# A change to a kernel

A Trainium2 kernel in raw Bass for eight cores. Each change is traced through the code before it is run; then its result is given, and at the end why.

## The inputs

From the reference program:

~~~python
kernel_name = 'mk_conv_seq_d1_conv_nchw256_8d740e'
_drawn_inputs = setup_inputs
def setup_inputs(seed: int = 0):
    np.random.seed(seed)
    _w = jnp.asarray
    def _rec_inputs():
        import jax
        import jax.numpy as jnp
        _gk = jax.random.key(seed)
        x = -0.0002091 + 1 * jax.random.normal(jax.random.fold_in(_gk, 1), (32, 256, 56, 56), jnp.float32)
        return x
    x = _rec_inputs()
    def _L0_conv_setup():
        import jax, jax.numpy as jnp
        import numpy as np
        B, C, H, W = (32, 256, 56, 56)
        WS = 7
        NH = 4
        DH = 64
        CMID = 256
        EPS = 1e-05
        def _depthwise(x, w):
            return jax.lax.conv_general_dilated(x, w, window_strides=(1, 1), padding='SAME', feature_group_count=x.shape[1], dimension_numbers=('NCHW', 'OIHW', 'NCHW'))
        key = jax.random.key(seed)
        ks = jax.random.split(key, 12)
        return {'x': jax.random.normal(ks[0], (B, C, H, W), jnp.float32), 'bn_gamma': jnp.ones((C,), jnp.float32), 'bn_beta': jnp.zeros((C,), jnp.float32), 'bn_mean': jnp.zeros((C,), jnp.float32), 'bn_var': jnp.ones((C,), jnp.float32), 'w_qk': jax.random.normal(ks[1], (2 * C, C), jnp.float32) * 0.05, 'w_v': jax.random.normal(ks[2], (CMID, C), jnp.float32) * 0.05, 'w_conv3': jax.random.normal(ks[3], (CMID, 1, 3, 3), jnp.float32) * 0.1, 'w_conv5': jax.random.normal(ks[4], (CMID, 1, 5, 5), jnp.float32) * 0.1, 'w_conv7': jax.random.normal(ks[5], (CMID, 1, 7, 7), jnp.float32) * 0.1, 'attn_w': jax.random.uniform(ks[6], (1, CMID, 1, 1), jnp.float32), 'c3_w': jax.random.uniform(ks[7], (1, CMID, 1, 1), jnp.float32), 'c5_w': jax.random.uniform(ks[8], (1, CMID, 1, 1), jnp.float32), 'c7_w': jax.random.uniform(ks[9], (1, CMID, 1, 1), jnp.float32), 'w_proj': jax.random.normal(ks[10], (C, CMID), jnp.float32) * 0.05}
    _L0_conv_all = _L0_conv_setup()
    _L0_conv_in = {k: v for k, v in _L0_conv_all.items() if k in ('bn_gamma', 'bn_beta', 'bn_mean', 'bn_var', 'w_qk', 'w_v', 'w_conv3', 'w_conv5', 'w_conv7', 'attn_w', 'c3_w', 'c5_w', 'c7_w', 'w_proj', )}
    del _L0_conv_all
    return {
        "x": x,
        "L0_conv_bn_gamma": _L0_conv_in["bn_gamma"],
        "L0_conv_bn_beta": _L0_conv_in["bn_beta"],
        "L0_conv_bn_mean": _L0_conv_in["bn_mean"],
        "L0_conv_bn_var": _L0_conv_in["bn_var"],
        "L0_conv_w_qk": _L0_conv_in["w_qk"],
        "L0_conv_w_v": _L0_conv_in["w_v"],
        "L0_conv_w_conv3": _L0_conv_in["w_conv3"],
        "L0_conv_w_conv5": _L0_conv_in["w_conv5"],
        "L0_conv_w_conv7": _L0_conv_in["w_conv7"],
        "L0_conv_attn_w": _L0_conv_in["attn_w"],
        "L0_conv_c3_w": _L0_conv_in["c3_w"],
        "L0_conv_c5_w": _L0_conv_in["c5_w"],
        "L0_conv_c7_w": _L0_conv_in["c7_w"],
        "L0_conv_w_proj": _L0_conv_in["w_proj"],
    }
def setup_inputs(seed=0):
    import zlib
    import numpy as np
    out = dict(_drawn_inputs(seed))
    spreads = {'L0_conv_bn_gamma': (1.0, 0.2),
     'L0_conv_bn_beta': (0.0, 0.1),
     'L0_conv_bn_mean': (0.0, 0.1),
     'L0_conv_bn_var': (1.0, 0.2)}
    factors = {}
    for name, (base, spread) in spreads.items():
        noise = np.random.default_rng([zlib.crc32(name.encode()), seed]).standard_normal(out[name].shape)
        drawn = base * np.exp(spread * noise) if base else spread * noise
        out[name] = jnp.asarray(drawn.astype(out[name].dtype))
    for name, factor in factors.items():
        out[name] = (out[name] * factor).astype(out[name].dtype)
    return out
~~~

## The kernel

This version passes the check below. Parts that the changes do not touch are left out, as marked.

~~~python
from contextlib import ExitStack
import concourse.bass as bass
from concourse import mybir
ALU = mybir.AluOpType
ACT = mybir.ActivationFunctionType
F32 = mybir.dt.float32
F16 = mybir.dt.float16
AX_X = mybir.AxisListType.X
NCORES = 8
P = 128
WS = 7
T = WS * WS
DH = 64
EPS = 1e-5
def window_attention_block(nc, x, w_qk_t, w_v_t, w_proj_t, bn, attn_w, conv7, conv5, conv3, conv_w, out):
    B, C, HW = x.shape
    H = W = 56
    N1, N2 = H // WS, W // WS
    KC = C // P
    ROW = N2 * T
    PAD = ROW + DH - T
    PAIRS = N2 // 2
    CP = P
    T2 = 2 * T
    BANK = 512
    WB = BANK // P
    NW = N1 * N2
    CB = BANK // NW
    CSTEPS = CP // (2 * CB)
    YW = 4
    SCALE = float(DH) ** -0.5
    G2 = 13
    UP = 64.0
# ... lines 34 to 39 stand in the diff
    with ctx:
        def sb(name, shape, dt=F32):
            return ctx.enter_context(nc.sbuf_tensor(name, shape, dt))
        def sem(name):
            return ctx.enter_context(nc.semaphore(name))
# ... lines 45 to 51 stand in the diff
        xf = sb("xf", [P, KC, ROW])
        xn = sb("xn", [P, 2, 2, KC, N2, DH], F16)
        q = sb("q", [P, 2, KC, PAD], F16)
        k = sb("k", [P, 2, KC, ROW], F16)
        kd_flat = sb("kd", [P, 2 * KC * 2 * ROW], F16)
        vc = sb("vc", [P, NW * CP])
        O = sb("O", [P, 2, N1, ROW])
# ... lines 59 to 65 stand in the diff
        rs = sb("rs", [P, 2, N2])
        wqk = sb("wqk", [P, 2, KC, 2 * C], F16)
        wv = sb("wv", [P, 2, KC, 2, CP], F16)
        wp = sb("wp", [P, 2, 2, C], F16)
        ident = sb("ident", [P, P])
        zero = sb("zero", [P, 1])
        bnp = sb("bnp", [P, 4, KC])
        bna = sb("bna", [P, 5, KC])
# ... lines 74 to 84 stand in the diff
        weff_flat = xc_flat[0:T, NS:NS + NF].rearrange("p (u c) -> p u c", u=2)
        weff = xc_flat[0:T, NS:NS + NF].rearrange("p (u o e d) -> p u o e d", u=2, o=KC, e=2)
        stage, used = O[:].rearrange("p e r t -> p (e r t)"), [0]
        def staged(n, parts=P):
            used[0] += n
            return stage[0:parts, used[0] - n:used[0]]
        NQ, NV = KC * 2 * C, KC * 2 * CP
        w_in = staged(NQ + NV + 2 * C)
        w7 = staged(KC * T).rearrange("p (o a b) -> p o a b", a=WS, b=WS)
        w5 = staged(KC * 25).rearrange("p (o a b) -> p o a b", a=5, b=5)
        w3 = staged(KC * 9).rearrange("p (o a b) -> p o a b", a=3, b=3)
        shift_f32 = staged(WS * G2 * WS, T).rearrange("p (c a b) -> p c a b", a=G2, b=WS)
        bn_loaded = sem("bn_loaded")
        loads = sem("const_loads")
        wqk_loaded = sem("wqk_loaded")
        wv_loaded = sem("wv_loaded")
        wp_loaded = sem("wp_loaded")
        pads_zero = sem("pads_zero")
        pool_chain = sem("pool_chain")
        ident_ready = sem("ident_ready")
        shift_drawn = sem("shift_drawn")
        shift_ready = sem("shift_ready")
        chain = sem("dve_chain")
        var_ready = sem("var_ready")
        aw_ready = sem("aw_ready")
        root_ready = sem("root_ready")
        bn_ready = sem("bn_ready")
        weff_ready = sem("weff_ready")
        taps_zero = sem("taps_cleared")
        weff_t_done = sem("weff_transposed")
        weff_hi = sem("weff_hi")
        weff_lo = sem("weff_lo")
        taps_done = sem("taps_in_psum")
        taps_hi = sem("taps_hi")
        taps_lo = sem("taps_lo")
        wqk_hi = sem("wqk_hi")
        wqk_lo = sem("wqk_lo")
        weights_hi = sem("weights_hi")
# ... lines 123 to 125 left out
        x_loaded = sem("x_loaded")
        stored = sem("stored")
        xf_ready = sem("xf_ready")
# ... lines 129 to 132 left out
        qk_lo = sem("qk_lo")
# ... lines 134 to 136 left out
        v_lo = sem("v_lo")
        s_done = sem("s_done")
        max_ready = sem("max_ready")
        s_read = sem("s_read")
        exp_ready = sem("exp_ready")
        sum_ready = sem("sum_ready")
        rec_ready = sem("rec_ready")
        p_ready = sem("p_ready")
# ... lines 145 to 151 stand in the diff
        conv_read = sem("conv_read")
        conv_read_b = sem("conv_second_read")
        ct_done = sem("ct_done")
        xcs_ready = sem("xcs_ready")
# ... lines 156 to 159 left out
        res_done = sem("res_done")
        R1, R2, R4 = N1, 2 * N1, 4 * N1
# ... lines 162 to 166 left out
        x_v = x.rearrange("b (k p) n -> b p k n", p=P)
        out_v = out.rearrange("b (k p) n -> b p k n", p=P)
        def rows_of(t, lo, hi):
            return t.rearrange("p (a i w) -> p a i w", a=WS, i=N1)[:, :, lo:hi]
        PIECES = 8
        def piece(t, c):
            n = HW * KC // PIECES
            kc, at = divmod(c * n, HW)
# ... lines 175 to 178 left out
        def tokens(t):
            return t.rearrange("p (j t) -> p j t", t=T)
        Pw = Pn[:, :, :, :, 0:T].rearrange("p (b r) o e k -> p b (r o e) k", b=2)
        S = ps[:, SB:SB + 2, 0:ROW].rearrange("p b (g k) -> p b g k", k=T)
        vq = vc[:].bitcast(F16).rearrange("p (u x c y) -> p u x c y", u=2, x=NW // YW, y=YW)
        conv = vc[0:T2].rearrange("p (h x c y) -> p h x c y", h=2, x=NW // YW, y=YW // 2)
        tap_cols = taps[:, 0:2 * CP * T2].rearrange("p (u c k) -> p u c k", u=2, c=CP)
        taps_f32 = taps[:].bitcast(F32)
        TAP_WORDS = (2 * CP * T2 + P - T2) // 2
# ... lines 188 to 194 stand in the diff
            n = slice((1 - half) * C, (2 - half) * C)
            return wqk[:, u, :, n], w_in[:, 0:NQ].rearrange("p (k n) -> p k n", k=KC)[:, :, n]
        def window(n):
# ... lines 198 to 205 stand in the diff
            return vq[:, u, x, ob * DH:(ob + 1) * DH, y]
        def pt_source(b):
            return ps[:, OB + b].rearrange("p (g q) -> p g q", q=DH)[:, :, 0:T]
        def conv_part(s, b):
            cps = slice((2 * s + b) * CB, (2 * s + b + 1) * CB)
            return conv[:, :, :, cps], ps[0:T2, CONVB[s] + b].rearrange("p (n h x y) -> p h x n y", n=CB, h=2, y=YW // 2)
# ... lines 212 to 224 stand in the diff
        def _(sp):
            def load(n, pieces):
                for c in pieces:
                    sp.dma_start(piece(xb[:, n % 2], c), piece(x_v[n], c)).then_inc(x_loaded, 16)
            def store(n, pieces):
                for c in pieces:
                    sp.dma_start(piece(out_v[n], c), piece(xb[:, n % 2], c)).then_inc(stored, 16)
            sp.dma_start(bnp[:], bn).then_inc(bn_loaded, 16)
# ... lines 233 to 273 stand in the diff
                    sp.wait_ge(res_done, B * R2 + 2 * (hi - 1) + kc + 1)
                    sp.dma_start(rows_of(out_v[last][:, kc], lo, hi),
                                 rows_of(xb[:, last % 2, kc], lo, hi)).then_inc(stored, 16)
            sp.wait_ge(stored, (last * PIECES + KC * (len(cuts) - 1)) * 16)
        @block.gpsimd
        def _(pool):
            nc.gpsimd.memset(zero[:], 0.0).then_inc(pads_zero, 1)
            nc.gpsimd.memset(ident[:], 0.0).then_inc(pool_chain, 1)
            nc.gpsimd.memset(ones[:], 1.0).then_inc(pool_chain, 1)
            nc.gpsimd.memset(shift_f32, 0.0).then_inc(pool_chain, 1)
            pool.wait_ge(pool_chain, 3)
            nc.gpsimd.affine_select(out=ident[:], in_=ident[:], compare_op=ALU.not_equal, fill=1.0, base=0,
                                    pattern=[[-1, P]], channel_multiplier=1).then_inc(ident_ready, 1)
            nc.gpsimd.memset(xn[:].rearrange("p u b k j t -> p (u b k j) t")[:, :, T:], 0.0).then_inc(pads_zero, 1)
            nc.gpsimd.memset(q[:].rearrange("p u o t -> p (u o) t")[:, :, ROW:], 0.0).then_inc(pads_zero, 1)
            nc.gpsimd.memset(kd_flat[:].bitcast(F32), 0.0).then_inc(pads_zero, 1)
            nc.gpsimd.memset(Pn[:].rearrange("p r o e k -> p (r o e) k")[:, :, T:], 0.0).then_inc(pads_zero, 1)
# ... lines 291 to 302 left out
            def split_xn(i, r):
                if r >= 2:
                    pool.wait_ge(v_done, i * R2 + 2 * (r - 1))
                    pool.wait_ge(qk_done, i * R4 + 4 * (r - 1))
                pool.wait_ge(xf_ready, KC * (i * R1 + r + 1))
                whole = xf[:].rearrange("p k (j t) -> p k j t", t=T)
                high, low = (xn[:, u, r % 2, :, :, 0:T] for u in range(2))
                nc.gpsimd.tensor_tensor(high, whole, ones[:].unsqueeze(2).unsqueeze(3).broadcast_to([P, KC, N2, T]),
                                        ALU.mult).then_inc(xn_hi, 1)
                pool.wait_ge(xn_hi, i * R1 + r)
                nc.gpsimd.tensor_tensor(low, whole, high, ALU.subtract).then_inc(xn_lo, 1)
            def normalise_p(i, r):
                for b in range(2):
                    pool.wait_ge(rec_ready, i * R2 + 2 * r + b + 1)
                    nc.gpsimd.tensor_tensor(Pw[:, b], Pw[:, b], rs[:, b].unsqueeze(2).broadcast_to([P, N2, T]),
                                            ALU.mult).then_inc(p_ready, 1)
            def xc_low(i, r):
                for b in range(2 if r < xc_pool(i) else 1):
                    t = slice(b * WB * T, (b + 1) * WB * T)
                    pool.wait_ge(xc_hi, i * R2 + 2 * r + b + 1)
# ... lines 323 to 329 stand in the diff
                ahead = i + 1 < B
                for r in range(1, N1):
                    normalise_p(i, r)
                    if ahead or r + 2 < N1:
# ... lines 334 to 336 left out
                if ahead:
                    normalise_p(i, N1)
                    split_xn(i, N1 + 2)
        @block.tensor
# ... lines 341 to 348 stand in the diff
                pe.wait_ge(shift_ready, 1)
                pe.wait_ge(weff_lo, 1)
# ... lines 351 to 363 stand in the diff
                m.then_inc(taps_done, 1)
# ... lines 365 to 376 stand in the diff
            def project_v(i, r, b):
# ... lines 378 to 398 stand in the diff
                b, s = p // 2, (p % 2 * KC + ob) * T2
                if r and g % N2 == 0:
                    pe.wait_ge(s_read, i * R2 + 2 * (r - 1) + b + 1)
                for n, (u, v) in enumerate(PASSES):
# ... lines 403 to 406 left out
            def all_scores(i, r):
                scores_start(i, r)
                for g in range(2 * N2):
                    scores(i, r, g)
# ... lines 411 to 419 stand in the diff
                        for ob in range(KC):
                            s = ((p % 2) * KC + ob) * P
                            m = nc.tensor.transpose(ps[:, OB + b, s:s + P],
# ... lines 423 to 436 stand in the diff
                if s == 0 and b == 0:
                    pe.wait_ge(v_lo, (i + 1) * R2)
                before = max((n for n in range(s) if CONVB[n] == first), default=None)
                if before is not None:
# ... lines 441 to 448 stand in the diff
                    cp = (2 * s + b) * CB + n8
                    for n, (u, v) in enumerate(PASSES):
                        at = (u * CP + cp) * T2
                        to = ps[:, first + b, n8 * NW:(n8 + 1) * NW].rearrange("p (h x y) -> p x h y", h=2, y=YW // 2)
# ... lines 453 to 455 left out
            def convolve(i, steps):
                for s in steps:
                    for b in range(2):
                        convolve_bank(i, s, b)
            def transpose_conv(i, r):
                if r == 0:
                    pe.wait_ge(conv_read, (i + 1) * CSTEPS)
                    pe.wait_ge(conv_read_b, (i + 1) * CSTEPS)
# ... lines 464 to 471 left out
            def project_out(i, r):
# ... lines 473 to 478 left out
                for ob in range(KC):
                    if r:
                        pe.wait_ge(res_done, (i + 1) * R2 + 2 * (r - 1) + ob + 1)
                    elif i + 1 < B:
                        pe.wait_ge(v_lo, (i + 1) * R2 + ob + 1)
# ... lines 484 to 489 left out
            pe.wait_ge(ident_ready, 1)
            pe.wait_ge(bn_ready, 1)
            for _ in range(WARM_UP):
                nc.tensor.transpose(ps[:, OB, 0:P], ident[:], ident[:])
            pe.wait_ge(pads_zero, 5)
            for half in range(2):
# ... lines 496 to 532 stand in the diff
                if ahead:
                    project_v(i, N1, 1)
                transpose_conv(i, 1)
                if ahead:
# ... lines 537 to 542 left out
                            scores(i, N1, g)
                    project_out(i, r)
        @block.scalar
        def _(act):
# ... lines 547 to 552 stand in the diff
            def normalise(i, r, halves=range(KC)):
                image = i + r // N1
                if image == 0 and r == 0:
                    act.wait_ge(x_first, 16 * KC)
                elif image == 0 and r == 1:
                    act.wait_ge(x_second, 16 * KC)
                elif image == 0 and r == 4:
                    act.wait_ge(x_loaded, 16 * KC)
                elif r == N1:
                    act.wait_ge(x_loaded, (KC + image * PIECES) * 16)
                if r:
                    act.wait_ge(xn_lo, i * R1 + r)
                for kc in halves:
                    nc.scalar.activation(
                        xf[:, kc].rearrange("p (j a b) -> p j a b", a=WS, b=WS),
                        pixels(xb[:, image % 2, kc], r % N1), ACT.Identity,
                        bias=bna[:, 3, kc:kc + 1], scale=bna[:, 2, kc:kc + 1]).then_inc(xf_ready, 1)
            def qk_high(i, r, groups):
                if r and 0 in groups:
                    act.wait_ge(s_done, i * R2 + 2 * r)
                for g in groups:
                    act.wait_ge(qk_done, i * R4 + 4 * r + g + 1)
                    nc.scalar.mul(*qk_parts(0, g), 1.0 / UP).then_inc(qk_hi, 1)
            def v_high(i, r, banks=range(2)):
                for b in banks:
                    if r == N1 and b == 0:
                        act.wait_ge(ct_done, i * R2 + 2)
                    act.wait_ge(v_done, i * R2 + 2 * r + b + 1)
                    for dst, src in v_parts(0, r, b):
                        m = nc.scalar.mul(dst, src, 1.0 / UP)
                    m.then_inc(v_hi, 1)
            def exponentials(i, r, halves=range(2)):
                for b in halves:
                    act.wait_ge(s_read, i * R2 + 2 * r + b + 1)
                    nc.scalar.activation(Pw[:, b], Pw[:, b], ACT.Exp, scale=SCALE).then_inc(exp_ready, 1)
            def pt_high(i, r, banks):
                for b in banks:
                    act.wait_ge(pt_done, i * R2 + 2 * r + b + 1)
# ... lines 591 to 602 stand in the diff
                act.wait_ge(conv_done, i * C2 + 2 * s + 1)
                nc.scalar.mul(*conv_part(s, 0), 1.0 / (UP * UP_OUT)).then_inc(conv_read, 1)
            def xc_high(i, r):
                if r >= 2:
                    act.wait_ge(proj_done, i * R2 + 2 * (r - 1))
                for b in range(2):
                    act.wait_ge(xcs_ready, i * R2 + 2 * r + b + 1)
                    t = slice(b * WB * T, (b + 1) * WB * T)
# ... lines 611 to 620 stand in the diff
                nc.scalar.mul(*wqk_half(half, 0), UP).then_inc(wqk_hi, 1)
            act.wait_ge(wv_loaded, 16)
            nc.scalar.mul(wv[:, 0].rearrange("p k e n -> p (k e n)"), w_in[:, NQ:NQ + NV], UP).then_inc(weights_hi, 1)
            act.wait_ge(pads_zero, 5)
# ... lines 625 to 666 stand in the diff
                for s in range(2, CSTEPS):
                    read_conv(i, s)
                if ahead:
                    v_high(i, N1, (0,))
# ... lines 671 to 680 left out
        def _(dve):
            steps = [0]
            def then(ins):
                steps[0] += 1
                ins.then_inc(chain, 1)
                dve.wait_ge(chain, steps[0])
# ... lines 687 to 702 left out
            def low(dst, whole, scale, high):
                return nc.vector.scalar_tensor_tensor(out=dst, in0=whole, scalar=scale, in1=high, op0=ALU.mult,
                                                      op1=ALU.subtract)
            def weights_low(n):
                w, cols, up = ((wv, slice(NQ, NQ + NV), UP), (wp, slice(NQ + NV, NQ + NV + 2 * C), UP_OUT))[n]
                dve.wait_ge(weights_hi, n + 1)
                names = "abc"[:len(w.shape) - 2]
                flat = f"p {' '.join(names)} -> p ({' '.join(names)})"
# ... lines 711 to 719 stand in the diff
                dve.wait_ge(wqk_hi, half + 1)
                high, w = wqk_half(half, 0)
                low(wqk_half(half, 1)[0], w, UP, high).then_inc(wqk_lo, 1)
            nc.vector.memset(sm[:], 0.0).then_inc(res_done, R2)
            def qk_low(i, r, groups):
                for g in groups:
                    dve.wait_ge(qk_hi, i * R4 + 4 * r + g + 1)
                    low(*qk_parts(1, g), 1.0 / UP, qk_parts(0, g)[0]).then_inc(qk_lo, 1)
            def v_low(i, r, banks=range(2)):
                for b in banks:
                    dve.wait_ge(v_hi, i * R2 + 2 * r + b + 1)
                    for (dst, src), (high, _) in zip(v_parts(1, r, b), v_parts(0, r, b)):
                        m = low(dst, src, 1.0 / UP, high)
                    m.then_inc(v_lo, 1)
# ... lines 734 to 753 left out
            def read_conv(i, s):
# ... lines 755 to 757 left out
                dst, src = conv_part(s, 1)
                nc.vector.tensor_scalar(dst, src, 1.0 / (UP * UP_OUT), None, ALU.mult).then_inc(conv_read_b, 1)
            def combine(i, r):
                if r == 0:
                    dve.wait_ge(o_read, (i + 1) * R2)
                for b in range(2):
                    dve.wait_ge(ct_done, i * R2 + 2 * r + b + 1)
                    t = slice(b * WB * T, (b + 1) * WB * T)
                    o = O[:, :, r, t].rearrange("p e (j q) -> p e j q", q=T)
                    nc.vector.tensor_tensor(
                        o, ps[:, CTB[r % 2] + b, 0:WB * T2].rearrange("p (j e q) -> p e j q", j=WB, e=2), o,
                        ALU.add).then_inc(xcs_ready, 1)
            def xc_low(i, r):
                t = slice(WB * T, 2 * WB * T)
                dve.wait_ge(xc_hi, i * R2 + 2 * r + 2)
                nc.vector.tensor_tensor(xc[:, 1, r % 2, :, t], O[:, :, r, t], xc[:, 0, r % 2, :, t],
                                        ALU.subtract).then_inc(xc_lo_b, 1)
            def residual(i, r):
                for ob in range(KC):
                    dve.wait_ge(proj_done, i * R2 + 2 * r + ob + 1)
                    px = pixels(xb[:, i % 2, ob], r)
# ... lines 779 to 794 stand in the diff
                    mid = w7[:, ob, o:o + m, o:o + m]
# ... lines 796 to 837 stand in the diff
                combine(i, 0)
                if ahead:
                    v_low(i, N1, (0,))
                if xc_pool(i) == 0:
# ... lines 842 to 855 left out
def kernel(x, L0_conv_bn_gamma, L0_conv_bn_beta, L0_conv_bn_mean, L0_conv_bn_var, L0_conv_w_qk, L0_conv_w_v,
# ... lines 857 to 862 left out
    B, C, H, W = x.shape
    KC = C // P
# ... lines 865 to 893 left out
~~~

## The check

Each version is built for the chip and then run in the instruction-level simulator with its race detector on. The run must end, and the outputs must be finite and agree with the reference within bounds. A version can fail by a data race, a semaphore race, a deadlock, NaN or inf, wrong values, a read of memory that it has not written, or a refusal by the build. The simulator fills memory that was never written with NaN and refuses most reads of bytes that still belong to an earlier tile. The race detector takes semaphore waits and drains, with what follows from them, as order. Queue order serves between TensorE's matmuls and transposes, except in the row-tile case below; on another engine it does not order a compute instruction's write after an earlier compute instruction's read, whatever the distance. It also counts as data races, when nothing orders them, two engines on one PSUM bank and 32-partition quadrant, reads included; two matmuls from different row tiles of one tiling mode into one bank and quadrant; and two Pool instructions in which different Q7 cores both read or both write the same 16 partitions, the cores being counted from each operand's start partition. A wait on an engine's compute instruction covers its earlier compute instructions. Most reads of SBUF or PSUM bytes last written under another tensor's name are refused, padding included.

## Change 1, to the kernel above

~~~diff
--- before.py
+++ after.py
@@ -34,6 +34,7 @@
     UP_OUT = 8.0
     PASSES = ((0, 0), (0, 1), (1, 0))
     NP = len(PASSES)
+    QUARTERS = ((0, 0), (1, 1), (0, 1), (1, 0))
     TAP_GROUPS = -(-T // WB)
     WARM_UP = 15
     ctx = ExitStack()
@@ -45,7 +46,7 @@
         ps = ctx.enter_context(nc.psum_tensor("ps", [P, 8, BANK], F32))
         QKB, VB, SB, OB = 0, 2, 4, 6
         QK_ORDER = (2, 3, 0, 1)
-        CONVB = (VB, SB, QKB, VB, SB, OB, SB, QKB)
+        CONVB = (QKB, SB, VB, QKB, SB, VB, OB, SB)
         CTB = (OB, QKB)
         LAST_V = max(n for n, bank in enumerate(CONVB) if bank == VB)
         xb = sb("xb", [P, 2, KC, HW])
@@ -59,7 +60,6 @@
         taps = sb("taps", [P, 2 * CP * T2 + P - T2], F16)
         Pn = sb("Pn", [P, PAIRS, KC, 2, DH])
         pt = sb("pt", [P, 2, 2, ROW], F16)
-        PT_flat = sb("PT", [P, 2 * 2 * 2 * ROW], F16)
         xc_flat = sb("xc", [P, 2 * 2 * 2 * ROW], F16)
         mx = sb("mx", [P, 2, N2])
         sm = sb("sm", [P, 2, N2])
@@ -74,11 +74,10 @@
         consts = sb("consts", [P, 2, KC])
         aw = sb("aw", [P, 2])
         ones = sb("ones", [P, 1])
+        warm = sb("warm", [P, 1])
         cw = sb("cw", [P, 3, KC])
         kd = kd_flat[:].rearrange("p (u o e w t) -> p u o e w t", u=2, o=KC, e=2, t=T)
         kd_rows = kd_flat[:].rearrange("p (u o e t) -> p u o e t", u=2, o=KC, e=2)
-        PT = PT_flat[:].rearrange("p (u e r o w q) -> p u e r o w q", u=2, e=2, r=PAIRS, o=KC, w=2)
-        PT_rows = PT_flat[:].rearrange("p (u e b q) -> p u e b q", u=2, e=2, b=2)
         xc = xc_flat[:].rearrange("p (u r e t) -> p u r e t", u=2, r=2, e=2)
         NS, NF = WS * G2 * WS, 2 * C
         shift = xc_flat[0:T, 0:NS].rearrange("p (c a b) -> p c a b", a=G2, b=WS)
@@ -145,7 +144,6 @@
         pt_done = sem("pt_done")
         pt_hi = sem("pt_hi")
         pt_lo = sem("pt_lo")
-        p_spread = sem("p_spread")
         pv_done = sem("pv_done")
         o_read = sem("o_read")
         conv_done = sem("conv_done")
@@ -188,7 +186,7 @@
         DVE_CLEARS, ACT_CLEARS = TAP_WORDS // 8, TAP_WORDS // 8
         CLEAR = TAP_WORDS // 16
         def qk_parts(u, g):
-            src = ps[:, QKB + g % 2, 0:ROW]
+            src = ps[:, (QKB, QKB + 1, VB, VB + 1)[g], 0:ROW]
             h = QK_ORDER[g]
             return (q[:, u, h, 0:ROW] if h < KC else k[:, u, h - KC]), src
         def wqk_half(half, u):
@@ -198,8 +196,9 @@
             return divmod(n, YW)
         def v_parts(u, r, b):
             x0 = (r % N1 * N2 + b * WB) // YW
+            bank = (VB if r == N1 else QKB) + b
             return [(vq[:, u, x0 + x],
-                     ps[:, VB + b, x * YW * CP:(x + 1) * YW * CP].rearrange("p (y c) -> p c y", y=YW))
+                     ps[:, bank, x * YW * CP:(x + 1) * YW * CP].rearrange("p (y c) -> p c y", y=YW))
                     for x in range(WB // YW)]
         def v_head(u, n, ob):
             x, y = window(n)
@@ -212,13 +211,12 @@
         def tap_part(g, u, e):
             n = min(WB, T - g * WB)
             return (tap_cols[DH * e:DH * e + T, u, :, T * e + g * WB:T * e + g * WB + n],
-                    ps[DH * e:DH * e + T, OB + u, 0:n * P].rearrange("p (k c) -> p c k", k=n))
-        TAPS_BY_ROW = (0, 0, 1, 3, 5, 7, 9, 11, TAP_GROUPS)
-        def v_leads(i, r):
-            return i == 0 or r != 1
+                    ps[DH * e:DH * e + T, SB + u, 0:n * P].rearrange("p (k c) -> p c k", k=n))
+        TAPS_BY_ROW = (0, 0, 0, 3, 5, 7, 9, 11, TAP_GROUPS)
         SCORES_BY_ROW = (0, 8, 12)
         SHIFT_ROWS, SUM_ROWS = (2, 3), (5, 6)
-        CONV_BEFORE = 3
+        CONV_BEFORE, CONV_BEFORE_LAST = 2, 3
+        LOADS_BY_ROW = {3: range(0, 3), 4: range(3, 6), 5: range(6, PIECES)}
         TAPS_IN_ROW = [range(*TAPS_BY_ROW[r:r + 2]) for r in range(N1)]
         block = ctx.enter_context(nc.Block())
         @block.sync
@@ -233,41 +231,33 @@
             for kc in range(KC):
                 sp.dma_start(rows_of(xb[:, 0, kc], 0, 1), rows_of(x_v[0][:, kc], 0, 1)).then_inc(x_first, 16)
             sp.dma_start(w_in[:, 0:NQ], w_qk_t).then_inc(wqk_loaded, 16)
-            for dst, src in ((w7, conv7), (w5, conv5), (w3, conv3), (cw[:], conv_w), (aw[:], attn_w)):
-                sp.dma_start(dst, src).then_inc(loads, 16)
             sp.dma_start(w_in[:, NQ:NQ + NV], w_v_t).then_inc(wv_loaded, 16)
             for kc in range(KC):
                 sp.dma_start(rows_of(xb[:, 0, kc], 1, 4), rows_of(x_v[0][:, kc], 1, 4)).then_inc(x_second, 16)
+            for dst, src in ((w7, conv7), (w5, conv5), (w3, conv3), (cw[:], conv_w), (aw[:], attn_w)):
+                sp.dma_start(dst, src).then_inc(loads, 16)
             sp.dma_start(w_in[:, NQ + NV:], w_proj_t).then_inc(wp_loaded, 16)
+            for kc in range(KC):
+                sp.dma_start(rows_of(xb[:, 0, kc], 4, N1), rows_of(x_v[0][:, kc], 4, N1)).then_inc(x_loaded, 16)
             def spread_k(i, r):
                 sp.wait_ge(qk_lo, i * R4 + 4 * r + KC)
                 for e in range(2):
                     p = slice(DH * e, DH * (e + 1))
                     sp.dma_start(kd_rows[p, :, :, e], k[p]).then_inc(k_spread, 16)
-            def spread_p(i, r):
-                if i == 0 and r == 0:
-                    sp.wait_ge(pads_zero, 6)
-                sp.wait_ge(pt_lo, i * R2 + 2 * (r + 1))
-                for e in range(2):
-                    p = slice(DH * e, DH * (e + 1))
-                    sp.dma_start(PT_rows[p, :, e], pt[p]).then_inc(p_spread, 16)
             spread_k(0, 0)
-            for kc in range(KC):
-                sp.dma_start(rows_of(xb[:, 0, kc], 4, N1), rows_of(x_v[0][:, kc], 4, N1)).then_inc(x_loaded, 16)
             half = PIECES // 2
             for i in range(B):
                 for r in range(1, N1 + 1):
                     if r < N1 or i + 1 < B:
                         spread_k(i, r)
-                    spread_p(i, r - 1)
                     if i and r <= 2:
                         if r == 1:
                             sp.wait_ge(res_done, (i + 1) * R2)
                         store(i - 1, range((r - 1) * half, r * half))
-                    if i + 1 < B and r in (3, 4):
+                    if i + 1 < B and r in LOADS_BY_ROW:
                         if r == 3:
                             sp.wait_ge(stored, i * PIECES * 16)
-                        load(i + 1, range((r - 3) * half, (r - 2) * half))
+                        load(i + 1, LOADS_BY_ROW[r])
             last, cuts = B - 1, (0, 5, N1)
             for lo, hi in zip(cuts, cuts[1:]):
                 for kc in range(KC):
@@ -323,7 +313,6 @@
                     nc.gpsimd.tensor_tensor(xc[:, 1, r % 2, :, t], O[:, :, r, t], xc[:, 0, r % 2, :, t],
                                             ALU.subtract).then_inc(xc_lo, 1)
             split_xn(0, 1)
-            nc.gpsimd.memset(PT_flat[:].bitcast(F32), 0.0).then_inc(pads_zero, 1)
             split_xn(0, 2)
             normalise_p(0, 0)
             for i in range(B):
@@ -341,8 +330,9 @@
         def _(pe):
             def transpose_weff():
                 pe.wait_ge(weff_ready, 1)
+                pe.wait_ge(s_read, 2)
                 for ob in range(KC):
-                    m = nc.tensor.transpose(ps[0:T, OB, ob * P:(ob + 1) * P],
+                    m = nc.tensor.transpose(ps[0:T, SB, ob * P:(ob + 1) * P],
                                             w7[:, ob].rearrange("p a b -> p (a b)"), ident[:])
                 m.then_inc(weff_t_done, 1)
             def build_taps(r, g):
@@ -351,13 +341,12 @@
                 if g:
                     pe.wait_ge(taps_hi, g)
                     pe.wait_ge(taps_lo, g)
-                if r >= 2:
-                    pe.wait_ge(o_read, 2 * (r - 1))
+                pe.wait_ge(s_read, 2 * r)
                 for k in range(g * WB, min(g * WB + WB, T)):
                     a, b = k // WS, k % WS
                     for u in range(2):
                         for e in range(2):
-                            to = ps[DH * e:DH * e + T, OB + u, (k % WB) * P:(k % WB + 1) * P]
+                            to = ps[DH * e:DH * e + T, SB + u, (k % WB) * P:(k % WB + 1) * P]
                             m = nc.tensor.matmul(to.rearrange("p (o d) -> p o d", d=DH),
                                                  shift[:, b, WS - 1 - a:2 * WS - 1 - a].rearrange("p a b -> p (a b)"),
                                                  weff[:, u, :, e], start=True, stop=True)
@@ -365,12 +354,16 @@
             def project_qk(i, r, groups):
                 pe.wait_ge(xn_lo, i * R1 + r + 1)
                 for g in groups:
-                    if r or g >= 2:
-                        pe.wait_ge(qk_lo, i * R4 + 4 * r + g - 1)
+                    if r and g < 2:
+                        pe.wait_ge(v_lo, i * R2 + 2 * (r - 1) + g + 1)
+                    elif r == 1:
+                        pe.wait_ge(res_done, (i + 1) * R2)
+                    if r and g >= 2:
+                        pe.wait_ge(qk_lo, i * R4 + 4 * (r - 1) + g + 1)
                     h = QK_ORDER[g]
                     for n, (u, v) in enumerate(PASSES):
                         for kc in range(KC):
-                            m = nc.tensor.matmul(tokens(ps[:, QKB + g % 2, 0:ROW]), wqk[:, u, kc, h * P:(h + 1) * P],
+                            m = nc.tensor.matmul(tokens(qk_parts(0, g)[1]), wqk[:, u, kc, h * P:(h + 1) * P],
                                                  xn[:, v, r % 2, kc, :, 0:T], start=(n == 0 and kc == 0),
                                                  stop=(n == NP - 1 and kc == KC - 1))
                     m.then_inc(qk_done, 1)
@@ -378,21 +371,25 @@
                 pe.wait_ge(xn_lo, i * R1 + r + 1)
                 if r == N1:
                     pe.wait_ge((conv_read, conv_read_b)[b], i * CSTEPS + LAST_V + 1)
-                elif r:
-                    pe.wait_ge(v_lo, i * R2 + 2 * (r - 1) + b + 1)
-                    if r == 1:
-                        pe.wait_ge(res_done, (i + 1) * R2)
+                else:
+                    pe.wait_ge(qk_lo, i * R4 + 4 * r + b + 1)
+                bank = (VB if r == N1 else QKB) + b
                 for j in range(b * WB, (b + 1) * WB):
                     for n, (u, v) in enumerate(PASSES):
                         for kc in range(KC):
                             for e in range(2):
-                                m = nc.tensor.matmul(ps[DH * e:DH * (e + 1), VB + b, j % WB * CP:(j % WB + 1) * CP],
+                                m = nc.tensor.matmul(ps[DH * e:DH * (e + 1), bank, j % WB * CP:(j % WB + 1) * CP],
                                                      xn[:, u, r % 2, kc, j], wv[:, v, kc, e],
                                                      start=(n == 0 and kc == 0), stop=(n == NP - 1 and kc == KC - 1))
                 m.then_inc(v_done, 1)
             def scores_start(i, r):
                 pe.wait_ge(qk_lo, i * R4 + 4 * (r + 1))
                 pe.wait_ge(k_spread, (i * R1 + r + 1) * 2 * 16)
+                if i == 0 and r == 1:
+                    pe.wait_ge(weff_lo, 1)
+                if i == 0 and r < N1:
+                    pe.wait_ge(taps_hi, TAPS_BY_ROW[r + 1])
+                    pe.wait_ge(taps_lo, TAPS_BY_ROW[r + 1])
             def scores(i, r, g):
                 p, ob, w = g // 4, g // 2 % 2, g % 2
                 t = (2 * p + w) * T
@@ -411,9 +408,6 @@
             def transpose_p(i, r):
                 if r:
                     pe.wait_ge(o_read, i * R2 + 2 * r)
-                if i == 0:
-                    pe.wait_ge(taps_hi, TAPS_BY_ROW[min(r + 2, N1)])
-                    pe.wait_ge(taps_lo, TAPS_BY_ROW[min(r + 2, N1)])
                 for b in range(2):
                     pe.wait_ge(p_ready, i * R2 + 2 * r + b + 1)
                     for p in range(2 * b, 2 * b + 2):
@@ -423,14 +417,17 @@
                                                     Pn[:, p, ob].rearrange("p e k -> p (e k)"), ident[:])
                     m.then_inc(pt_done, 1)
             def attend(i, r):
-                pe.wait_ge(p_spread, (i * R1 + r + 1) * 2 * 16)
+                pe.wait_ge(pt_lo, i * R2 + 2 * (r + 1))
                 pe.wait_ge(v_lo, i * R2 + 2 * (r + 1))
                 for j in range(N2):
                     for n, (u, v) in enumerate(PASSES):
-                        for ob in range(KC):
-                            to = ps[DH * ob:DH * (ob + 1), OB + j // WB, j % WB * T2:(j % WB + 1) * T2]
-                            m = nc.tensor.matmul(tokens(to), v_head(u, r * N2 + j, ob),
-                                                 PT[:, v, :, j // 2, ob, j % 2], start=(n == 0), stop=(n == NP - 1))
+                        for e, ob in QUARTERS:
+                            rows = slice(DH * e, DH * (e + 1))
+                            at = (j // 2 % 2 * KC + ob) * T2 + j % 2 * T
+                            m = nc.tensor.matmul(ps[DH * ob:DH * (ob + 1), OB + e, j * T:(j + 1) * T],
+                                                 v_head(u, r * N2 + j, ob)[rows],
+                                                 pt[rows, v, j // WB, at:at + T],
+                                                 start=(n == 0), stop=(n == NP - 1))
                 m.then_inc(pv_done, 1)
             def convolve_bank(i, s, b):
                 first = CONVB[s]
@@ -441,8 +438,8 @@
                     pe.wait_ge((conv_read, conv_read_b)[b], i * CSTEPS + before + 1)
                 elif first == SB:
                     pe.wait_ge(s_read, (i + 1) * R2)
-                elif first == QKB and i + 1 < B:
-                    pe.wait_ge(qk_lo, (i + 1) * R4 + 4)
+                elif first in (QKB, VB) and i + 1 < B:
+                    pe.wait_ge(qk_lo, (i + 1) * R4 + 4 * (first == VB) + 2 * (first == QKB))
                 elif first == OB:
                     pe.wait_ge(o_read, (i + 1) * R2)
                 for n8 in range(CB):
@@ -496,37 +493,35 @@
                 pe.wait_ge(wqk_lo, half + 1)
                 project_qk(0, 0, (2 * half, 2 * half + 1))
             pe.wait_ge(weights_lo, 1)
-            for e in range(2):
-                project_v(0, 0, e)
-            transpose_weff()
+            for b in range(2):
+                project_v(0, 0, b)
             all_scores(0, 0)
-            for g in TAPS_IN_ROW[0]:
-                build_taps(0, g)
             for i in range(B):
                 ahead = i + 1 < B
                 for r in range(1, N1 + 1):
                     taps_here = TAPS_IN_ROW[r] if i == 0 and r < N1 else ()
-                    if r < N1 and v_leads(i, r):
-                        project_v(i, r, 0)
-                        for g in taps_here[0:1]:
-                            build_taps(r, g)
-                        project_v(i, r, 1)
-                        for g in taps_here[1:]:
-                            build_taps(r, g)
+                    before = 0 if r < N1 else CONV_BEFORE if ahead else CONV_BEFORE_LAST
                     if r < N1 or ahead:
                         project_qk(i, r, (0, 1))
-                    transpose_p(i, r - 1)
+                    for g in taps_here[0:1]:
+                        build_taps(r, g)
                     if r < N1 or ahead:
                         project_qk(i, r, (2, 3))
-                    if r < N1 and not v_leads(i, r):
+                    else:
+                        convolve(i, range(before))
+                    transpose_p(i, r - 1)
+                    if i == 0 and r == 1:
+                        transpose_weff()
+                    for g in taps_here[1:]:
+                        build_taps(r, g)
+                    if r < N1:
                         for b in range(2):
                             project_v(i, r, b)
-                    if r < N1:
                         all_scores(i, r)
-                    else:
-                        convolve(i, range(CONV_BEFORE))
+                    elif ahead:
+                        convolve(i, range(before))
                     attend(i, r - 1)
-                convolve(i, range(CONV_BEFORE, CSTEPS))
+                convolve(i, range(before, CSTEPS))
                 if ahead:
                     project_v(i, N1, 0)
                 transpose_conv(i, 0)
@@ -547,6 +542,7 @@
             act.wait_ge(var_ready, 1)
             nc.scalar.activation(bna[:, 1], bna[:, 0], ACT.Sqrt).then_inc(root_ready, 1)
             act.wait_ge(pads_zero, 1)
+            nc.scalar.activation(warm[:], zero[:], ACT.Exp)
             nc.scalar.copy(taps_f32[:, DVE_CLEARS:DVE_CLEARS + ACT_CLEARS],
                            zero[:].broadcast_to([P, ACT_CLEARS])).then_inc(taps_zero, 1)
             act.wait_ge(bn_ready, 1)
@@ -591,12 +587,8 @@
                     nc.scalar.copy(tokens(pt[:, 0, b]), pt_source(b)).then_inc(pt_hi, 1)
             def read_o(i, r):
                 act.wait_ge(pv_done, i * R1 + r + 1)
-                if i == 0 and r == 0:
-                    act.wait_ge(aw_ready, 1)
                 for e in range(2):
-                    nc.scalar.mul(O[:, e, r].rearrange("p (b j q) -> p b j q", b=2, j=WB),
-                                  ps[:, OB:OB + 2, 0:WB * T2].rearrange("p b (j e q) -> p e b j q", e=2, q=T)[:, e],
-                                  aw[:, e:e + 1]).then_inc(o_read, 1)
+                    nc.scalar.mul(O[:, e, r], ps[:, OB + e, 0:ROW], aw[:, e:e + 1]).then_inc(o_read, 1)
             def read_conv(i, s):
                 if s == 0:
                     act.wait_ge(pv_done, (i + 1) * R1)
@@ -611,10 +603,9 @@
                     nc.scalar.copy(xc[:, 0, r % 2, :, t], O[:, :, r, t]).then_inc(xc_hi, 1)
             def read_taps(g):
                 act.wait_ge(taps_done, g + 1)
-                for u in range(2 - g % 2):
-                    for e in range(2):
-                        m = nc.scalar.copy(*tap_part(g, u, e))
-                    m.then_inc((taps_hi, taps_lo)[u], 1)
+                for e in range(2):
+                    m = nc.scalar.copy(*tap_part(g, 0, e))
+                m.then_inc(taps_hi, 1)
             normalise(0, 0)
             act.wait_ge(wqk_loaded, 16)
             for half in range(2):
@@ -625,42 +616,40 @@
             qk_high(0, 0, (0, 1))
             normalise(0, 1)
             qk_high(0, 0, (2, 3))
-            act.wait_ge(loads, 16 * 5)
-            nc.scalar.mul(aw[:], aw[:], 1.0 / UP_OUT).then_inc(aw_ready, 1)
-            act.wait_ge(wp_loaded, 16)
-            nc.scalar.mul(wp[:, 0].rearrange("p e n -> p (e n)"), w_in[:, NQ + NV:], UP_OUT).then_inc(weights_hi, 1)
-            for e in range(2):
-                v_high(0, 0, (e,))
-            act.wait_ge(weff_t_done, 1)
-            nc.scalar.mul(weff_flat[:, 0], ps[0:T, OB, 0:C], UP).then_inc(weff_hi, 1)
+            v_high(0, 0)
             normalise(0, 2)
-            act.wait_ge(taps_zero, 3)
-            for g in TAPS_IN_ROW[0]:
-                read_taps(g)
             for i in range(B):
                 ahead = i + 1 < B
                 for r in range(1, N1 + 1):
                     taps_here = TAPS_IN_ROW[r] if i == 0 and r < N1 else ()
                     if i == 0 or r > 1:
                         exponentials(i, r - 1)
+                    if r < N1 or ahead:
+                        qk_high(i, r, (0, 1))
                     if r >= 2:
                         read_o(i, r - 2)
-                    lead = (0, 1) if r < N1 and v_leads(i, r) else ()
-                    v_high(i, r, lead[0:1])
-                    for g in taps_here:
+                    for g in taps_here[0:1]:
                         read_taps(g)
-                    if r < N1 or ahead:
-                        qk_high(i, r, (0,))
-                    v_high(i, r, lead[1:2])
-                    if r < N1 or ahead:
-                        qk_high(i, r, (1,))
-                    pt_high(i, r - 1, (0, 1))
+                    if r < N1 and (ahead or r + 2 < N1):
+                        normalise(i, r + 2, (0,))
                     if r < N1 or ahead:
                         qk_high(i, r, (2, 3))
-                    if r < N1 and not v_leads(i, r):
+                    pt_high(i, r - 1, (0, 1))
+                    if i == 0 and r == 1:
+                        act.wait_ge(weff_t_done, 1)
+                        nc.scalar.mul(weff_flat[:, 0], ps[0:T, SB, 0:C], UP).then_inc(weff_hi, 1)
+                        act.wait_ge(loads, 16 * 5)
+                        nc.scalar.mul(aw[:], aw[:], 1.0 / UP_OUT).then_inc(aw_ready, 1)
+                        act.wait_ge(wp_loaded, 16)
+                        nc.scalar.mul(wp[:, 0].rearrange("p e n -> p (e n)"), w_in[:, NQ + NV:],
+                                      UP_OUT).then_inc(weights_hi, 1)
+                        act.wait_ge(taps_zero, 3)
+                    for g in taps_here[1:]:
+                        read_taps(g)
+                    if r < N1:
                         v_high(i, r)
-                    if r < N1 and (ahead or r + 2 < N1):
-                        normalise(i, r + 2)
+                        if ahead or r + 2 < N1:
+                            normalise(i, r + 2, (1,))
                 for s in (0, 1):
                     read_conv(i, s)
                 read_o(i, N1 - 1)
@@ -711,9 +700,11 @@
                 low(w[:, 1].rearrange(flat), w_in[:, cols], up, w[:, 0].rearrange(flat)).then_inc(weights_lo, 1)
             whole = xf[:].rearrange("p k (j t) -> p k j t", t=T)
             high0, low0 = (xn[:, u, 0, :, :, 0:T] for u in range(2))
+            dve.wait_ge(ident_ready, 1)
             for kc in range(KC):
                 dve.wait_ge(xf_ready, kc + 1)
-                then(nc.vector.tensor_copy(high0[:, kc], whole[:, kc]))
+                then(nc.vector.tensor_tensor(high0[:, kc], whole[:, kc],
+                                             ones[:].unsqueeze(2).broadcast_to([P, N2, T]), ALU.mult))
                 m = nc.vector.tensor_tensor(low0[:, kc], whole[:, kc], high0[:, kc], ALU.subtract)
             m.then_inc(xn_lo, 1)
             for half in range(2):
@@ -779,16 +770,11 @@
                     nc.vector.tensor_tensor(px, ps[:, VB + ob, 0:ROW].rearrange("p (j a b) -> p j a b", a=WS, b=WS),
                                             px, ALU.add).then_inc(res_done, 1)
             def read_taps(g):
-                if g % 2 == 0:
-                    return
                 dve.wait_ge(taps_done, g + 1)
                 for e in range(2):
                     m = nc.vector.tensor_copy(*tap_part(g, 1, e))
                 m.then_inc(taps_lo, 1)
-            weights_low(0)
-            qk_low(0, 0, (0, 1))
-            dve.wait_ge(loads, 16 * 5)
-            for ob in range(KC):
+            def merge_taps(ob):
                 then(nc.vector.tensor_scalar(w7[:, ob], w7[:, ob], cw[:, 0, ob:ob + 1], None, ALU.mult))
                 for n, (w, m) in enumerate(((w5, 5), (w3, 3))):
                     o = (WS - m) // 2
@@ -796,42 +782,40 @@
                     then(nc.vector.scalar_tensor_tensor(out=mid, in0=w[:, ob], scalar=cw[:, n + 1, ob:ob + 1],
                                                         in1=mid, op0=ALU.mult, op1=ALU.add))
                 one = w7[:, ob, WS // 2, WS // 2:WS // 2 + 1]
-                m = nc.vector.tensor_scalar(one, one, 1.0, None, ALU.add)
-                if ob + 1 < KC:
-                    then(m)
-            m.then_inc(weff_ready, 1)
+                return nc.vector.tensor_scalar(one, one, 1.0, None, ALU.add)
+            weights_low(0)
+            qk_low(0, 0, (0, 1))
+            dve.wait_ge(loads, 16 * 5)
+            then(merge_taps(0))
             qk_low(0, 0, (2, 3))
-            dve.wait_ge(shift_drawn, 1)
-            nc.vector.tensor_copy(shift, shift_f32).then_inc(shift_ready, 1)
             v_low(0, 0)
-            dve.wait_ge(weff_hi, 1)
-            low(weff_flat[:, 1], ps[0:T, OB, 0:C], UP, weff_flat[:, 0]).then_inc(weff_lo, 1)
             softmax_shift(0, 0)
-            weights_low(1)
-            dve.wait_ge(taps_zero, 3)
-            for g in TAPS_IN_ROW[0]:
-                read_taps(g)
             for i in range(B):
                 ahead = i + 1 < B
                 for r in range(1, N1 + 1):
                     taps_here = TAPS_IN_ROW[r] if i == 0 and r < N1 else ()
                     if i == 0 or r > 1:
                         softmax_sum(i, r - 1)
-                    lead = (0, 1) if r < N1 and v_leads(i, r) else ()
-                    v_low(i, r, lead[0:1])
-                    for g in taps_here:
+                    if i == 0 and r == 1:
+                        merge_taps(1).then_inc(weff_ready, 1)
+                        dve.wait_ge(shift_drawn, 1)
+                        nc.vector.tensor_copy(shift, shift_f32).then_inc(shift_ready, 1)
+                    if r < N1 or ahead:
+                        qk_low(i, r, (0, 1))
+                    for g in taps_here[0:1]:
                         read_taps(g)
                     if r < N1 or ahead:
-                        qk_low(i, r, (0,))
-                    v_low(i, r, lead[1:2])
-                    if r < N1 or ahead:
-                        qk_low(i, r, (1,))
+                        qk_low(i, r, (2, 3))
                     pt_low(i, r - 1, (0, 1))
-                    if r < N1 or ahead:
-                        qk_low(i, r, (2, 3))
-                    if r < N1 and not v_leads(i, r):
+                    if i == 0 and r == 1:
+                        dve.wait_ge(weff_hi, 1)
+                        low(weff_flat[:, 1], ps[0:T, SB, 0:C], UP, weff_flat[:, 0]).then_inc(weff_lo, 1)
+                        weights_low(1)
+                        dve.wait_ge(taps_zero, 3)
+                    for g in taps_here[1:]:
+                        read_taps(g)
+                    if r < N1:
                         v_low(i, r)
-                    if r < N1:
                         softmax_shift(i, r)
                 for s in range(CSTEPS):
                     read_conv(i, s)
~~~

### Trace

1. Hunks in order.
- `QUARTERS` is added. `CONVB` becomes (QKB,SB,VB,QKB,SB,VB,OB,SB). `PT_flat`, `PT`, `PT_rows` and `p_spread` go; `warm` is added.
- `qk_parts` uses banks 0,1,2,3 for groups 0..3. `v_parts` uses QKB+b, or VB+b at r == N1. `tap_part` reads SB+u.
- Row tables: `TAPS_BY_ROW`, `CONV_BEFORE`, `CONV_BEFORE_LAST`, `LOADS_BY_ROW`.
- SP: constant and image loads are reordered, `spread_p` is removed, and the next image arrives in 3+3+2 pieces.
- Pool: the PT memset (sixth `pads_zero`) is removed.
- PE: taps and the weff transpose move to SB. There are new waits in `project_qk`, `project_v`, `scores_start` and `convolve_bank`. `attend` reads `pt` in 64-row tiles. The row order is new.
- ACT: a warm Exp, no `aw_ready` wait, a new `read_o` pattern, hi taps only, `normalise` in halves.
- DVE: first split by `tensor_tensor`, `merge_taps` split in two, lo taps always, new row order.

2. Constants: N1 = N2 = 8, T = 49, ROW = 392, R1 = 8, R2 = 16, R4 = 32, CSTEPS = 8, TAP_GROUPS = 13, B = 4 if the batch is split over eight cores. `TAPS_IN_ROW`: rows 0 and 1 empty, row 2 is 0..2, row 3 is 3,4, and row 7 is 11,12. All 13 are built.

3. `attend` indices. The transposes put pair p, head ob at column block (p%2*KC+ob)*128, and `pt_source` compacts it to ((p%2*2+ob)*2+w)*49 in `pt[:, u, p//2]`. The new `at = (j // 2 % 2 * KC + ob) * T2 + j % 2 * T` with `j // WB` is the same place: j = 5 gives b = 1, w = 1, at = ob*98+49. Partitions are (e k), so `rows` selects head half e, and V has its e half on the same rows. Output goes to bank OB+e, partitions DH*ob, columns j*49, 392 in all. `O[:, e, r]` from `ps[:, OB + e, 0:ROW]` has the same (j q) order.

4. Do row tiles meet in a bank? Rows 0-63 always write bank 6 and rows 64-127 always bank 7. Each (e, ob) has its own bank and quadrants, so `start` at n = 0 clears nobody else's open group. j is outermost, so groups follow one another. Pad rows 49..63 are written: `pt` from Pn's zeroed pads, V from xn's zeroed pads. Last trip's `m` carries `pv_done`; the Trainium skill's TensorE page says matmuls complete in program order, and the wait covers the earlier ones. Closed.

5. Can `pt` be overwritten while `attend` reads it? `pt_high(i,r)` waits `pt_done`. For r > 0, `transpose_p` first waits `o_read` at i*16+2r, after attend(r-1). At r = 0 of a later image its transposes follow `attend` on the PE queue. Closed by the `pt_done` wait. The body of `pt_low` is left out; its increments number two per row in what is printed.

6. QKB hand-overs. `project_v(i,r,b)` waits `qk_lo` 32i+4r+b+1, the group in that bank. `project_qk` g < 2 waits `v_lo` 16i+2(r-1)+g+1. At i = 1, r = 1 that count concerns VB, so who used QKB last? transpose_conv(0,7), in CTB[1] = QKB. `xc_high` waits `xcs_ready`, which is after combine's read; the project_out(0,7) waits on xc are left out. The old code also had no direct wait, but the new code adds no earlier PE access here: QK groups 0,1 led row 1 before too. The order rests on xc feeding that projection.

7. VB hand-overs. Groups 2,3 wait `qk_lo` 32i+4(r-1)+g+1, the same group of the previous row. At r = 1 the branch `elif r == 1` is reached by g = 2 (g < 2 takes the first branch) and waits `res_done` (i+1)*16; the DVE memset supplies the first 16. Row 8's V goes to VB after `LAST_V` = 5, that is 8i+6. Closed.

8. Convolutions. Steps 0,1,2 use three distinct pairs. With an image ahead, QKB waits `qk_lo` (i+1)*32+2 and VB +4. In the last image QKB was last V of row 7, covered by `v_lo` (i+1)*16 at s = b = 0. VB was row 7's groups 2,3, covered by `scores_start`'s `qk_lo`. SB waits `s_read`. Steps 3,4,5,7 wait on steps 0,1,2,4, and step 6 waits `o_read`. Could running three before attend deadlock? ACT reads step 0 only after `pv_done` (i+1)*8, and none of the three needs a conv read. ACT then does `read_o` before step 2, so step 6 gets its count. No cycle.

9. Taps in SB. transpose_weff waits `s_read` 2. ACT reads SB, DVE waits `weff_hi`, and scores_start(0,1) waits `weff_lo`. build_taps(2,0) waits `s_read` 4 and `weff_lo`; later groups wait both tap counts. `scores_start(0,r)` waits TAPS_BY_ROW[r+1]: 0, 0, 3, ..., 13. ACT reads only SB and DVE only SB+1. `taps_zero` 3 is waited on both in row 1. Closed.

10. Without the `aw_ready` wait, does `read_o(0,0)` read stale `aw`? It is written by ACT in row 1 and read in row 2. The ScalarE pointer case needs real order. After the aw write ACT runs v_high(0,1), which increments `v_hi`; DVE waits it, then runs softmax_shift(0,1), which raises `s_read`; ACT's exponentials(0,1) waits `s_read` 3 and 4 before `read_o(0,0)`. The chain covers the aw write.

11. Staging in O: read_o(0,0) is in row 2. Staged wqk, wv, wp, w7 and shift are consumed in row 1 or before, by DVE before that same `s_read` and by PE before `weff_t_done`. Closed.

12. Deadlock in row 1: DVE runs merge_taps(1) before its qk_low, needing only `loads` and `then`. PE reaches transpose_weff after transpose_p(0,0), whose `p_ready` needs Pool after split_xn(0,2), which needs normalise(0,2), issued before the loop. ACT's normalise(0,3) waits `xn_lo` 3, that split. weights_low(1) waits `weights_hi` 2, from ACT after `weff_hi`. In a middle row r = 4, normalise(i,6) waits split 5, behind normalise_p(3), fed by softmax_sum(3) at the row's start. It ends.

13. Loads: ACT waits for image i+1 at normalise(i,8), row 6; SP issued its last pieces in row 5 after spread_k(i,5). Both waits at image 0, r = 4 fall in ACT row 2, before load(1), which needs `qk_lo` 14. The counts do not mix.

14. Small ones. DVE's `ones` read waits `ident_ready`, which follows `pool_chain` 3. Both inputs of that tensor_tensor start at partition 0. `warm` is written only, and reads `zero` after `pads_zero` 1. `pads_zero` 5 matches five increments. Space shrinks by PT.

15. No fault was found. The riskiest new accesses are the split-K `attend` tiles, closed by bank OB+e, and `aw`, closed by `s_read` in `exponentials`. Residual doubt lies in lines left out around `project_out` and `pt_low`. The forecast is that it passes.

Verdict before the run: it passes the check (chance of passing: 87 in 100).

### Result

The version passed the check. It also gave the right result on a Trainium2 chip.

## Why change 1 passed

A near version failed with a data race:

~~~text
RaceCondition: Single-core race (core 0)
READ(ones) without proper synchronization with prior op WRITE(ones) which is Pool instruction #7, but this READ is only synchronized with Pool instructions through #5.
Prior Instruction I-230 :  PL Memset out=[dt.float32@ones_set:[[1, 128], [1, 1]]] mode=Const constant=1065353216  update:S[pool_chain]++1
Current Instruction I-13909 : DVE TensorTensor wait:S[xf_ready]>=1 out=[dt.float16@xn_set:[[4096, 128], [64, 8], [1, 49]]] in=[dt.float32@xf_set:[[784, 128], [1, 392]], dt.float32@ones_set:[[1, 128], [0, 8], [0, 49]]] op=AluOpType.mult  update:S[dve_chain]++1
~~~

From that version to this one:

~~~diff
--- before.py
+++ after.py
@@ -701,4 +701,5 @@
             whole = xf[:].rearrange("p k (j t) -> p k j t", t=T)
             high0, low0 = (xn[:, u, 0, :, :, 0:T] for u in range(2))
+            dve.wait_ge(ident_ready, 1)
             for kc in range(KC):
                 dve.wait_ge(xf_ready, kc + 1)
~~~

The change replaces DVE's first `tensor_copy` with a `tensor_tensor` that also reads `ones[:]`, which a Pool memset writes. The new read could most easily have had no order behind it. The line `dve.wait_ge(ident_ready, 1)` supplies it: Pool runs `pool.wait_ge(pool_chain, 3)` after its memsets of `ident`, `ones` and `shift_f32`, and only then issues the `affine_select` that increments `ident_ready`. One wait therefore covers the `ones` memset.

The near version differs in that line alone. Its message names the pair: the `ones` memset, Pool instruction #7, against the DVE TensorTensor that waits on `S[xf_ready]>=1`. That wait orders DVE after the first activation of ACT's `normalise(0, 0)`, and the printed ACT wait on Pool before it is `act.wait_ge(pads_zero, 1)`, met by the memset of `zero`. The `ones` memset comes two memsets later, which fits "only synchronized with Pool instructions through #5"; that #5 is the `zero` memset is likely, as the message does not name it.

The deciding rule, that one engine's read needs a semaphore path from another engine's write, fits the message's "without proper synchronization"; the skill's overview also says that engines run in parallel and synchronize only through semaphores. This version also gave the right result on a chip; the near version on a chip: not run.

The trace in hindsight. The forecast was right. Step 14 decides the case: it closes the new `ones` read by `ident_ready`, which follows `pool_chain` 3, exactly the wait that the near version lacks. Step 15 ranks `attend` and `aw` as the riskiest accesses; the near run shows that the `ones` read needed its own closing line. Step 6 rests on left-out `project_out` lines for the order after transpose_conv(0,7), and step 5 leaves the body of `pt_low` open; step 10 uses `softmax_shift`, whose body is not printed either. The pass settles these doubts for the simulator's check only.

To carry over. When a copy is replaced by an operation that reads an extra constant, follow the reader's waits back to that constant's own write: a wait that reaches only an earlier memset on the same engine does not cover a later one.
